# A change to a kernel

A Trainium2 kernel in raw Bass. Each change is traced through the code before it is run; then its result is given, and at the end why.

## The inputs

From the reference program:

~~~python
kernel_name = 'mk_flamingo_gated_d2_seqx_r8_73eee4'
~~~

The reference program's inputs, by name, type and shape:

~~~text
x: float32 [4, 256, 512]
ctx_4096: float32 [4, 64, 512]
mask_1x1xSxS2_ff0: float32 [1, 1, 256, 64]
g_xattn: float32 [2]
g_ffn: float32 [2]
L0_xattn_Wq: float32 [512, 4096]
L0_xattn_Wk: float32 [512, 512]
L0_xattn_Wv: float32 [512, 512]
L0_xattn_Wo: float32 [4096, 512]
L0_ffn_Wg: float32 [1376, 512]
L0_ffn_Wu: float32 [1376, 512]
L0_ffn_Wd: float32 [512, 1376]
L0_ffn_ag: float32 [1376]
L0_ffn_au: float32 [1376]
L0_ffn_ad: float32 [512]
L1_xattn_q_proj_w: float32 [4096, 512]
L1_xattn_k_proj_w: float32 [1024, 512]
L1_xattn_v_proj_w: float32 [1024, 512]
L1_xattn_o_proj_w: float32 [512, 4096]
L1_xattn_q_norm_w: float32 [128]
L1_xattn_k_norm_w: float32 [128]
L1_ffn_W_gate: float16 [1792, 512]
L1_ffn_W_up: float16 [1792, 512]
L1_ffn_W_down: float16 [512, 1792]
~~~

## The kernel

This version passes the check below. Parts that the changes do not touch are left out, as marked.

~~~python
from contextlib import ExitStack
import concourse.bass as bass
from concourse import mybir
F32 = mybir.dt.float32
F32R = mybir.dt.float32r
F16 = mybir.dt.float16
ALU = mybir.AluOpType
ACT = mybir.ActivationFunctionType
AX_X = mybir.AxisListType.X
P = 128
BATCH, SEQ, DM = 4, 256, 512
CTX = 64
HD = 128
HEADS = 32
KV0, KV1 = 4, 8
KC = DM // P
NT = BATCH * SEQ // P
TB = SEQ // P
# ... lines 19 to 31 left out
def flamingo_two_layers(nc, x, ctxT, mask, g_xattn, g_ffn, wq0, wk0, wv0, wo0, wg0T, wu0T, wd0T,
# ... lines 33 to 38 left out
    def f32(ap):
        return ap.bitcast(F32)
    with ctx:
# ... lines 42 to 110 left out
        vw_hi = sb(r1, "vw_hi", [P, 2, 2, 2, DM], F32R)
        vw_lo = sb(r1, "vw_lo", [P, 2, 2, 2, DM], F32R)
# ... lines 113 to 124 left out
        wk1_hi = sb(r1, "wk1_hi", [P, 2, KC, HD], F32R)
        wk1_lo = sb(r1, "wk1_lo", [P, 2, KC, HD], F32R)
# ... lines 127 to 132 left out
        p1T_hi = sb(r1, "p1T_hi", [P, 2, SEQ], F32R)
        p1T_lo = sb(r1, "p1T_lo", [P, 2, SEQ], F32R)
# ... lines 135 to 151 left out
        t1_bank, w1_bank, o1_bank, kv1_bank = bank_t[0], bank_t[1], bank_t[2], bank_o
# ... lines 153 to 156 left out
        s_x = [sem(f"x_loaded{i}") for i in range(NT)]
# ... lines 158 to 167 left out
        l_xn, l_tr, l_hi, l_lo = sem("ln_out_done"), sem("ln_transposed"), sem("ln_hi_done"), sem("ln_lo_done")
# ... lines 169 to 187 left out
        b_ss, b_var, b_rms = sem("b_q_ss"), sem("b_q_var"), sem("b_q_rms")
        b_s, b_cross, b_add, b_log, b_mask = sem("b_scores"), sem("b_q_k_lo"), sem("b_added"), sem("b_logit"), sem("b_masked")
        b_max, b_sub, b_exp = sem("b_max"), sem("b_sub"), sem("b_exp")
        b_sum, b_rec, b_norm = sem("b_sum"), sem("b_recip"), sem("b_norm")
        b_t, b_thi, b_tlo = sem("b_pT"), sem("b_pT_hi"), sem("b_pT_lo")
        b_w, b_whi, b_wlo = sem("b_vw"), sem("b_vw_hi"), sem("b_vw_lo")
        b_o, b_acc = sem("b_out"), sem("b_acc")
# ... lines 195 to 253 left out
        def chunk_wait(eng, k, per=0, it=0):
            eng.wait_ge(s_stage[k % RING], landed[k] + (it * (landed[k + per] - landed[k]) if per else 0))
# ... lines 256 to 265 left out
        def _(sp):
# ... lines 267 to 300 left out
            sp.wait_ge(s_out, 16 * NT)
        def ve_ln_stats(ve, k, b, x_ready):
            for t in (2 * b, 2 * b + 1):
                x_ready(t)
                ve.bn_stats(ln_stats[:, t, :], x_sb[:, t, :]).then_inc(l_stats, 1)
            for t in (2 * b, 2 * b + 1):
                ve.wait_ge(l_stats, NT * k + t + 1)
                ve.bn_aggr(ln_mv[:, t, :], ln_stats[:, t, :]).then_inc(l_mv, 1)
            ve.wait_ge(l_mv, NT * k + 2 * b + 2)
            ve.tensor_scalar(ln_var[:, 2 * b:2 * b + 2], ln_mv[:, 2 * b:2 * b + 2, 1], EPS, None,
                             ALU.add).then_inc(l_var, 1)
        def po_ln(po, k, b):
            po.wait_ge(l_var, BATCH * k + b + 1)
            po.tensor_tensor(ln_rstd[:, 2 * b:2 * b + 2], ln_var[:, 2 * b:2 * b + 2], neg_half[:, 0:2],
                             ALU.pow).then_inc(l_rstd, 1)
        def ve_ln_norm(ve, k, b):
            ve.wait_ge(l_rstd, BATCH * k + b + 1)
            if BATCH * k + b >= 2:
                ve.wait_ge(l_tr, NT * k + 2 * b - 2)
            for t in (2 * b, 2 * b + 1):
                ve.tensor_scalar(ln_out[:, t % 4, :], x_sb[:, t, :], ln_mv[:, t, 0:1], ln_rstd[:, t:t + 1],
                                 ALU.subtract, ALU.mult).then_inc(l_xn, 1)
        def pe_ln(pe, k, b, banks):
            for t in (2 * b, 2 * b + 1):
                pe.wait_ge(l_xn, NT * k + t + 1)
                for c in range(KC):
                    mm = pe.transpose(banks[t % 2][:, c * P:(c + 1) * P], ln_out[:, t % 4, c * P:(c + 1) * P], ident[:, :])
                mm.then_inc(l_tr, 1)
        def ac_ln(ac, k, b, banks):
            for t in (2 * b, 2 * b + 1):
                ac.wait_ge(l_tr, NT * k + t + 1)
                ac.activation(xT_hi[:, :, t * P:(t + 1) * P], banks[t % 2][:, :].rearrange("p (c n) -> p c n", c=KC),
                              ACT.Copy).then_inc(l_hi, 1)
        def ve_ln_lo(ve, k, b, banks):
            for t in (2 * b, 2 * b + 1):
                ve.wait_ge(l_hi, NT * k + t + 1)
                ve.tensor_tensor(xT_lo[:, :, t * P:(t + 1) * P], banks[t % 2][:, :].rearrange("p (c n) -> p c n", c=KC),
                                 f32(xT_hi[:, :, t * P:(t + 1) * P]), ALU.subtract).then_inc(l_lo, 1)
# ... lines 339 to 341 left out
        ln3_banks = (bank_a, bank_b)
        x_after = (lambda eng, t: eng.wait_ge(s_x[t], 16),
                   lambda eng, t: eng.wait_ge(a_acc, 4 * (KV0 * UNITS0 - BATCH + t // TB) + TB + t % TB + 1 + 2),
                   lambda eng, t: eng.wait_ge(F[0]["x"], t + 1),
                   lambda eng, t: eng.wait_ge(b_acc, 1 + 2 * BATCH * KV1 - NT + t + 1))
# ... lines 347 to 454 left out
        def pe_unit0(pe, g, i, last):
# ... lines 456 to 461 left out
            if last and i >= 14:
                if i == 14:
                    pe.wait_ge(a_exp, 4 * KV0 * UNITS0 + 2)
                else:
                    pe.wait_ge(l_lo, NT + 2)
# ... lines 467 to 494 left out
        def pe_attn0(pe):
# ... lines 496 to 499 left out
            pe_ln(pe, 0, 1, ln0_banks[1])
            pe_vT(pe, vT_bank[2], 2)
            pe.wait_ge(l_lo, 4)
            pe_k(pe, k_bank[0], 0)
            pe_ln(pe, 0, 2, ln0_banks[0])
            pe_vT(pe, vT_bank[0], 0)
            pe_ln(pe, 0, 3, ln0_banks[1])
            pe.wait_ge(l_lo, NT)
# ... lines 508 to 537 left out
        def split_hi(ac, dst, src, done):
            ac.activation(dst, src, ACT.Copy).then_inc(done, 1)
# ... lines 540 to 558 left out
        def ac_q(ac, g, blk):
            ac.wait_ge(a_q, per_g(UNITS0, g) + blk + 1)
            ac.activation(qT_hi[:, blk % 4, :], bank_a[:, :], ACT.Copy, scale=SCALE).then_inc(a_qhi, 1)
        def k_dst(t, n):
            if n < 2:
                return t[:, 2 * n:2 * n + 2, 0:SEQ]
            return t[:, :, SEQ:KVL0]
# ... lines 566 to 569 left out
        def ac_k(ac, g, step, bank, n):
            ac.wait_ge(a_k, per_g(3, g) + step + 1)
            ac.activation(k_dst(k_hi, n), k_src(bank, n), ACT.Copy).then_inc(a_khi, 1)
        def ac_vT(ac, g, step, bank, n):
            ac.wait_ge(a_vT, per_g(3, g) + step + 1)
            if n < 2:
                ac.activation(vT[:, 2 * n:2 * n + 2, 0:2, :], bank[:, :].rearrange("p (b t n) -> p b t n", b=2, t=2),
                              ACT.Copy).then_inc(a_vTc, 1)
            else:
                src = bank[:, 0:BATCH * CTX].rearrange("p (b r n) -> p b r n", b=BATCH, r=1)
                ac.activation(vT[:, :, 2, :].rearrange("p b (r n) -> p b r n", r=2),
                              src.broadcast_to([P, BATCH, 2, CTX]), ACT.Copy).then_inc(a_vTc, 1)
        def v_src(bank):
            return bank[:, 0:NCH0 * P].rearrange("p (t n) -> p t n", t=NCH0)
        def ac_v(ac, g, b, bank):
            ac.wait_ge(a_v, per_g(BATCH, g) + b + 1)
            ac.activation(v_hi[:, b, :, :], v_src(bank), ACT.Copy).then_inc(a_vhi, 1)
# ... lines 587 to 589 left out
        def ac_pT(ac, g, i, step, last):
            ac.wait_ge(a_t, per_g(3 * UNITS0, g) + 3 * i + step + 1)
            ac.activation(pT_hi[:, PT_ORDER[step], :], pT_bank_of(i, step, last)[:, :], ACT.Copy).then_inc(a_thi, 1)
        def ac_unit0(ac, g, i, last):
# ... lines 594 to 607 left out
            ac.activation(oT_hi[:, :], bank_o[:, :], ACT.Copy).then_inc(a_ohi, 1)
            if last and i == 13:
                ac.wait_ge(a_q, KV0 * UNITS0)
                ac_gu(ac, 0, 0, 0, 0, 0)
            if last and i >= 14:
                ac_ln(ac, 1, i - 14, ln1_banks)
                if i == 14:
                    ac_gu(ac, 0, 1, 1, 0, 0)
# ... lines 616 to 674 left out
        def ve_add0(ve, g, i, hh, c):
            t, j = TB * (i % 4) + c, 2 * hh + c
# ... lines 677 to 691 left out
        def ve_unit0(ve, g, i, last):
# ... lines 693 to 699 left out
            if last and i >= 14:
                ve_ln_norm(ve, 1, i - 14)
            ve.wait_ge(a_ohi, per_g(UNITS0, g) + i + 1)
            ve.tensor_tensor(oT_lo[:, :], bank_o[:, :], f32(oT_hi[:, :]), ALU.subtract).then_inc(a_olo, 1)
            if last and i >= 14:
                ve_ln_lo(ve, 1, i - 14, ln1_banks)
# ... lines 706 to 728 left out
            if last and i in (13, 14):
                ve_ln_stats(ve, 1, i - 13, lambda t: x_after[1](ve, t))
# ... lines 731 to 764 left out
        def po_dup(po, g, i):
            po.wait_ge(a_exp, per_g(4 * UNITS0, g) + 4 * i + 4 + 2)
            po.tensor_tensor(prob[:, i % 2, :, KVL0:NCH0 * P], prob[:, i % 2, :, SEQ:KVL0],
                             ones[:, 0:1].rearrange("p (j n) -> p j n", n=1).broadcast_to([P, 4, CTX]),
                             ALU.mult).then_inc(a_dup, 1)
        def po_unit0(po, g, i, last):
            if not (last and i + 2 >= UNITS0):
                po_dup(po, g, i + 2)
            if last and i >= 14:
                po_ln(po, 1, i - 14)
# ... lines 775 to 790 left out
        def steps(eng, nf, step):
            for half in range(2):
# ... lines 793 to 796 left out
                with eng.Fori(0, rounds) as it:
# ... lines 798 to 817 left out
        def pe_down(pe, n, m, ms):
# ... lines 819 to 823 left out
            for q in range(4):
                if f == 0 and half == 1:
                    pe.wait_ge(s["x"], q + 1)
                for k, (h, w) in enumerate(passes):
                    mm = pe.matmul(ffn_acc[q][:, :], t[h][:, par, q * P:(q + 1) * P], t[w][:, par, :],
                                   start=f == 0 and k == 0, stop=f == nf - 1 and k == len(passes) - 1)
                if f == nf - 1:
# ... lines 831 to 840 stand in the diff
                    pe_gu(pe, n, m + 1, ms + 1)
                if finish:
                    pe.wait_ge(F[n]["h_lo"], m + 1)
                    pe_ln(pe, *finish, (ffn_g[ms % 2], ffn_u[ms % 2]))
                if ms == 0:
                    x_done(pe)
                pe_down(pe, n, m, ms)
                if finish:
                    pe.wait_ge(l_lo, NT * finish[0] + 2 * finish[1] + 2)
            steps(pe, NFS[n], step)
        def ac_gu(ac, n, m, ms, it, per):
            t, s = ffn_t[n], F[n]
            k = ffn_at[n]["gu", ms]
            chunk_wait(ac, k, per, it)
            if ms >= 2:
                ac.wait_ge(s["up"], m - 1)
            ac.activation(t["gu_hi"][:, ms % 2], gu_view(slot(k) if n == 0 else slot16(k)),
                          ACT.Copy).then_inc(s["gu_hi"], 1)
        def ac_wd(ac, n, m, ms, it, per):
# ... lines 860 to 868 left out
            ac.activation(t["wd_hi"][:, ms % 2, :], (slot(k) if n == 0 else slot16(k))[:, 0:DM],
                          ACT.Copy).then_inc(s["wd_hi"], 1)
        def ac_silu(ac, n, m, ms):
# ... lines 872 to 877 left out
            ac.activation(t["h_hi"][:, ms % 2, :], t["h"][:, ms % 2, :], ACT.Copy).then_inc(s["h_hi"], 1)
        def ac_ffn(ac, n, x_done):
            total = 2 * NFS[n]
            x_done(ac)
            ac_wd(ac, n, 0, 0, 0, 0)
            ac_silu(ac, n, 0, 0)
            ac_gu(ac, n, 2, 2, 0, 0)
            ac_wd(ac, n, 1, 1, 0, 0)
            def step(m, ms, it, per):
                _, finish = ffn_ln(n, ms)
                if finish:
                    ac_ln(ac, *finish, (ffn_g[ms % 2], ffn_u[ms % 2]))
                if ms + 1 < total:
                    ac_silu(ac, n, m + 1, ms + 1)
                if ms + 3 < total:
                    ac_gu(ac, n, m + 3, ms + 3, it, per)
                if ms + 2 < total:
                    ac_wd(ac, n, m + 2, ms + 2, it, per)
                if n == 0 and ms == total - 3:
                    ac_wkv1(ac, 0, wk1_hi)
                if n == 0 and ms == total - 2:
                    ac_wq1(ac, 0, 0, 0)
                    ac_wq1(ac, 0, 0, 1)
                if n == 0 and ms == total - 1:
                    ac_wkv1(ac, 1, wv1_hi)
                    ac_wo1(ac, 0, 0, 0)
                    ac_wo1(ac, 0, 0, 1)
            steps(ac, NFS[n], step)
# ... lines 906 to 919 left out
        def ve_ffn_x(ve, n, half):
            t, s = ffn_t[n], F[n]
            for q in range(4):
# ... lines 923 to 929 left out
                    ve.wait_ge(s["scaled"], tile + 1)
                    ve.tensor_tensor(x_sb[:, tile, :], x_sb[:, tile, :], t["scaled"][:, q % 2, :],
                                     ALU.add).then_inc(s["x"], 1)
# ... lines 933 to 941 stand in the diff
                    ve_ln_lo(ve, *finish, (ffn_g[ms % 2], ffn_u[ms % 2]))
                if ms + 1 < 2 * nf:
                    ve_h(ve, n, m + 1, ms + 1)
                for k, b in begin:
                    ve_ln_stats(ve, k, b, lambda t: x_after[k](ve, t))
                for k, b in begin:
                    ve_ln_norm(ve, k, b)
                if ms % nf == nf - 1:
                    ve_ffn_x(ve, n, ms // nf)
            steps(ve, nf, step)
# ... lines 952 to 960 left out
        def po_ffn(po, n):
# ... lines 962 to 966 left out
            def step(m, ms, it, per):
# ... lines 968 to 971 left out
                if n == 0 and ms == total - 3:
                    po_wkv(po, wk1_hi, wk1_lo, b_wkv_hi, b_wkv_lo, 1)
# ... lines 974 to 981 left out
                for k, b in begin:
                    po_ln(po, k, b)
# ... lines 984 to 987 left out
        UNITS1 = 2 * BATCH
# ... lines 989 to 992 left out
        def nth(jj, i):
            return jj * UNITS1 + i
        def group(jj, i):
            return 2 * jj + i // BATCH
        def pe_q1(pe, jj, i, part):
            b = i % BATCH
            if b == 0:
                pe.wait_ge(b_wq_lo, group(jj, i) * 2 + part + 1)
            for hh in range(2):
                mm = project(pe, (bank_a, bank_b)[part][:, hh * SEQ:(hh + 1) * SEQ],
                             (lambda k: wq1_hi[:, part, k, hh * HD:(hh + 1) * HD],
                              lambda k: wq1_lo[:, part, k, hh * HD:(hh + 1) * HD]),
                             (lambda k: xT_hi[:, k, b * SEQ:(b + 1) * SEQ], lambda k: xT_lo[:, k, b * SEQ:(b + 1) * SEQ]))
            mm.then_inc(b_q, 1)
        def kq_moving(i, h, c, twice):
            k_at = (i // BATCH % 2 * BATCH + i % BATCH) * 2 * CTX
            q_at = K1 + twice * Q1 + h * SEQ + c * P
# ... lines 1010 to 1014 left out
        def pe_s1(pe, jj, i, part, first=False):
            n = 2 * nth(jj, i) + part
            if not first:
                pe.wait_ge(b_add, n)
            if part == 0 and i % BATCH == 0:
                pe.wait_ge(b_klo, group(jj, i) + 1)
            pe.wait_ge(b_qlo, n + 1)
            pe.wait_ge(b_q2, n + 1)
            for h in (2 * part, 2 * part + 1):
                for c in range(TB):
                    for lo, q in enumerate((q1T_hi, q1T_lo)):
# ... lines 1026 to 1031 stand in the diff
                pe.wait_ge(b_vlo, 2 * group(jj, i + 3) + 2)
            if i - 1 == KROW_UNIT and not last:
                pe.wait_ge(b_krs, jj + 2)
            if i - 1 in KT_UNITS and not last:
                pe.wait_ge(b_klo, 2 * jj + 3 + KT_UNITS.index(i - 1))
            for hp in range(2):
                for c in range(TB):
                    at = c * GH1 + 2 * hp
                    mm = pe.transpose(t1_bank[:, (hp * TB + c) * P:(hp * TB + c + 1) * P],
                                      prob1n[:, at:at + 2, :].rearrange("p a n -> p (a n)"), ident[:, :])
            mm.then_inc(b_t, 1)
        def pe_vw(pe, jj, n, h, first=False):
            if n % 2 == 0 and h % 2 == 0:
                if h == 0:
                    pe.wait_ge(b_vlo, jj * 4 + n + 2)
                pe.wait_ge(b_wo_lo, jj * 4 + n + h // 2 + 1)
            if not first:
                pe.wait_ge(b_wlo, jj * 32 + n * 8 + 2 * h)
            at = (h % 2) * CTX
            v = [t[:, n % 2].rearrange("p r n -> p (r n)")[:, at:at + 2 * CTX] for t in (v1_hi, v1_lo)]
# ... lines 1052 to 1065 stand in the diff
        def pe_krow(pe, pair, bank):
            pe.wait_ge(b_wkv_lo, 2 * pair + 1)
            for c in range(2):
                mm = project(pe, bank[:, c * 2 * HD:(c + 1) * 2 * HD],
                             (lambda k: cT_hi[:, k, c * P:(c + 1) * P], lambda k: cT_lo[:, k, c * P:(c + 1) * P]),
                             (lambda k: wk1_hi[:, :, k, :], lambda k: wk1_lo[:, :, k, :]))
# ... lines 1072 to 1082 left out
        def pe_unit1(pe, jj, i, last):
            ahead2, ahead3 = not (last and i + 2 >= UNITS1), not (last and i + 3 >= UNITS1)
            pe_p1T(pe, jj, i, last)
            if ahead2:
                pe_s1(pe, jj, i + 2, 0)
                pe_vw(pe, jj, i // 2 + 1, i % 2 * 2)
# ... lines 1089 to 1098 stand in the diff
            if i == V1_UNITS[0]:
                pe_v1(pe, 2 * jj + 1, 1, t1_bank)
            if not last:
                if i == V1_UNITS[1]:
                    pe_v1(pe, 2 * jj + 2, 0, t1_bank)
                if i == KROW_UNIT:
                    pe_krow(pe, jj + 1, t1_bank)
                if i in KT_UNITS:
                    pe_kT(pe, jj + 1, KT_UNITS.index(i), t1_bank)
# ... lines 1108 to 1113 stand in the diff
            pe_v1(pe, 0, 0, bank_s[0])
            pe_q1(pe, 0, 0, 0)
            pe.wait_ge(F[0]["x"], NT)
            pe_q1(pe, 0, 0, 1)
# ... lines 1118 to 1120 left out
            pe_vw(pe, 0, 0, 0, first=True)
            pe_ln(pe, 2, 2, ln2_banks)
            pe.wait_ge(b_klo, 2)
            pe_s1(pe, 0, 0, 0, first=True)
            pe_q1(pe, 0, 1, 0)
            pe_vw(pe, 0, 0, 1)
            pe_s1(pe, 0, 0, 1)
            pe_q1(pe, 0, 1, 1)
            pe.wait_ge(l_lo, 2 * NT + 6)
            pe_ln(pe, 2, 3, ln2_banks)
            pe_vw(pe, 0, 0, 2)
            pe_s1(pe, 0, 1, 0)
            pe_q1(pe, 0, 2, 0)
            pe_s1(pe, 0, 1, 1)
            pe_vw(pe, 0, 0, 3)
            pe_q1(pe, 0, 2, 1)
            pe.wait_ge(l_lo, 3 * NT)
# ... lines 1138 to 1145 stand in the diff
            ac.activation(q1T_hi[:, 2 * part:2 * part + 2, :], src, ACT.Copy).then_inc(b_qhi, 1)
# ... lines 1147 to 1155 stand in the diff
                yield rows, (n % 2, half ^ (h % 2), h // 2)
        def ac_vw(ac, jj, n, h):
            ac.wait_ge(b_w, jj * 16 + n * 4 + h + 1)
            for rows, (a, b, c) in vw_halves(n, h):
                ac.activation(vw_hi[rows, a, b, c, :], w1_bank[rows, :], ACT.Copy).then_inc(b_whi, 1)
        def s1_scores(part, r):
            return bank_ss[:, part:part + 2, :].rearrange("p c (h n) -> p c h n", h=2)[:, :, :, r * CTX:(r + 1) * CTX]
        def s1_logit(i, part):
            return logit[:, i % 2].rearrange("p (c h) n -> p c h n", c=TB)[:, :, 2 * part:2 * part + 2, :]
        def ac_cross(ac, jj, i, part, first=False):
            if part == 0 and not first:
                ac.wait_ge(b_exp, nth(jj, i) - 1)
            ac.wait_ge(b_s, 2 * nth(jj, i) + part + 1)
            ac.activation(s1_logit(i, part), s1_scores(part, 1), ACT.Copy).then_inc(b_cross, 1)
        def ac_exp1(ac, jj, i, first=False):
            ac.wait_ge(b_sub, nth(jj, i) + 1)
            if not first:
                ac.wait_ge(b_norm, nth(jj, i))
            ac.activation(prob1[:, :, :], logit[:, i % 2], ACT.Exp).then_inc(b_exp, 1)
# ... lines 1175 to 1177 left out
        def ac_krow(ac, pair, bank):
            rows = bank[:, :].rearrange("p (c w n) -> p c w n", c=2, w=2)
            ac.wait_ge(b_kr, pair + 1)
            ac.activation(k_row[:, :, :, :], rows, ACT.Copy)
            ac.activation(k_sq[:, :, :, :], rows, ACT.Square).then_inc(b_krs, 1)
        def ac_v1(ac, g, bank):
            ac.wait_ge(b_v, g + 1)
            for dst, src in v1_copies(v1_hi, bank[:, 0:BATCH * CTX]):
                ac.activation(dst, src, ACT.Copy).then_inc(b_vhi, 1)
# ... lines 1187 to 1207 left out
        def ac_unit1(ac, jj, i, last):
            ahead2, ahead3 = not (last and i + 2 >= UNITS1), not (last and i + 3 >= UNITS1)
            more, n = not (last and i >= BATCH), i // BATCH + 1
# ... lines 1211 to 1219 stand in the diff
            if i == WV_UNIT and not last:
                ac.wait_ge(b_v, 2 * jj + 2)
                ac_wkv1(ac, 2 * jj + 3, wv1_hi)
# ... lines 1223 to 1226 left out
            if ahead2:
                ac_vw(ac, jj, i // 2 + 1, i % 2 * 2)
            if not (last and i + 1 >= UNITS1):
                ac_exp1(ac, jj, i + 1)
            if ahead3:
                ac_q1(ac, jj, i + 3, 0)
# ... lines 1233 to 1236 left out
            if ahead2:
                ac_cross(ac, jj, i + 2, 1)
                ac_vw(ac, jj, i // 2 + 1, i % 2 * 2 + 1)
            if not last:
                if i == KROW_UNIT:
                    ac_krow(ac, jj + 1, t1_bank)
                if i in KT_UNITS:
                    ac_kT(ac, jj + 1, KT_UNITS.index(i), t1_bank)
            if i == V1_UNITS[0]:
                ac_v1(ac, 2 * jj + 1, t1_bank)
            if i == V1_UNITS[1] and not last:
# ... lines 1248 to 1253 stand in the diff
            ac.wait_ge(F[0]["x"], NT)
            ac_q1(ac, 0, 0, 0)
            ac_q1(ac, 0, 0, 1)
            ac_kT(ac, 0, 0, kv1_bank)
            ac_kT(ac, 0, 1, bank_s[1])
            ac_vw(ac, 0, 0, 0)
            ac_ln(ac, 2, 2, ln2_banks)
            ac_cross(ac, 0, 0, 0, first=True)
            ac_q1(ac, 0, 1, 0)
            ac_vw(ac, 0, 0, 1)
            ac_cross(ac, 0, 0, 1)
            ac_q1(ac, 0, 1, 1)
            ac_ln(ac, 2, 3, ln2_banks)
            ac_vw(ac, 0, 0, 2)
            ac_cross(ac, 0, 1, 0, first=True)
            ac_exp1(ac, 0, 0, first=True)
            ac_q1(ac, 0, 2, 0)
            ac_cross(ac, 0, 1, 1)
            ac_vw(ac, 0, 0, 3)
            ac_q1(ac, 0, 2, 1)
# ... lines 1274 to 1281 stand in the diff
        def ve_q1(ve, jj, i, part):
            ve.wait_ge(b_qhi, 2 * nth(jj, i) + part + 1)
# ... lines 1284 to 1292 stand in the diff
            ve.wait_ge(b_cross, n)
            for h in (2 * part, 2 * part + 1):
                for c in range(TB):
                    gram = s1_block(i, h, c)[:, P:2 * P]
                    at = place1(h, i)
                    mm = ve.scalar_tensor_tensor(out=gram, in0=gram, scalar=1.0, in1=ident[:, :], op0=ALU.mult,
                                                 op1=ALU.mult, accum_out=q_ss[:, c, at:at + 1])
            mm.then_inc(b_ss, 1)
            ve.tensor_tensor(s1_logit(i, part), s1_scores(part, 0), s1_logit(i, part), ALU.add).then_inc(b_add, 1)
            if part == 1:
                ve.wait_ge(b_ss, n)
                ve.tensor_scalar(q_var[:, :], q_ss[:, :, :].rearrange("p c h -> p (c h)"), 1.0 / HD, EPS, ALU.mult,
                                 ALU.add).then_inc(b_var, 1)
        def ve_log_max(ve, jj, i):
            ve.wait_ge(b_mask, nth(jj, i) + 1)
            ve.tensor_reduce(mx1[:, :], logit[:, i % 2], AX_X, ALU.max).then_inc(b_max, 1)
        def ve_rec1(ve, jj, i):
            n = nth(jj, i) + 1
            ve.wait_ge(b_exp, n)
            ve.tensor_reduce(sum1[:, :], prob1[:, :, :], AX_X, ALU.add).then_inc(b_sum, 1)
            ve.wait_ge(b_sum, n)
            ve.reciprocal(rinv1[:, :], sum1[:, :]).then_inc(b_rec, 1)
        def ve_vw(ve, jj, n, h):
            at = jj * 32 + n * 8 + 2 * h
            for half, (rows, (a, b, c)) in enumerate(vw_halves(n, h)):
                ve.wait_ge(b_whi, at + half + 1)
                ve.tensor_tensor(vw_lo[rows, a, b, c, :], w1_bank[rows, :], f32(vw_hi[rows, a, b, c, :]),
                                 ALU.subtract).then_inc(b_wlo, 1)
        def ve_add1(ve, jj, i, c):
            t = TB * (i % BATCH) + c
            ve.wait_ge(b_o, 2 * nth(jj, i) + c + 1)
            ve.scalar_tensor_tensor(out=x_sb[:, t, :], in0=o1_bank[:, :], scalar=tg[:, 1:2],
                                    in1=x_sb[:, t, :], op0=ALU.mult, op1=ALU.add).then_inc(b_acc, 1)
# ... lines 1326 to 1344 left out
                                    op1=ALU.subtract).then_inc(b_klo, 1)
        def ve_unit1(ve, jj, i, last):
            ahead2, ahead3 = not (last and i + 2 >= UNITS1), not (last and i + 3 >= UNITS1)
# ... lines 1348 to 1355 stand in the diff
            if not (last and i + 1 >= UNITS1):
                ve_rec1(ve, jj, i + 1)
# ... lines 1358 to 1365 stand in the diff
            if not last:
                if i == KROW_UNIT:
                    ve_kss(ve, jj + 1)
                if i == KROW_UNIT + 1:
                    ve_knorm(ve, jj + 1)
                if i in KT_UNITS:
                    ve_kT(ve, jj + 1, KT_UNITS.index(i), t1_bank)
            if i == V1_UNITS[0]:
                ve_v1(ve, 2 * jj + 1, t1_bank)
# ... lines 1375 to 1384 stand in the diff
            ve_v1(ve, 0, bank_s[0])
            ve_knorm(ve, 0)
            ve_q1(ve, 0, 0, 0)
            ve_ln_norm(ve, 2, 2)
            ve_q1(ve, 0, 0, 1)
            ve_kT(ve, 0, 0, kv1_bank)
            ve_kT(ve, 0, 1, bank_s[1])
            ve_vw(ve, 0, 0, 0)
            ve_ln_lo(ve, 2, 2, ln2_banks)
            ve_s1(ve, 0, 0, 0)
            ve_ln_stats(ve, 2, 3, lambda t: x_after[2](ve, t))
            ve_q1(ve, 0, 1, 0)
            ve_vw(ve, 0, 0, 1)
            ve_s1(ve, 0, 0, 1)
            ve_ln_norm(ve, 2, 3)
            ve_q1(ve, 0, 1, 1)
            ve_ln_lo(ve, 2, 3, ln2_banks)
            ve_vw(ve, 0, 0, 2)
            ve_log_max(ve, 0, 0)
            ve_s1(ve, 0, 1, 0)
            ve_rec1(ve, 0, 0)
            ve_q1(ve, 0, 2, 0)
            ve_s1(ve, 0, 1, 1)
            ve_vw(ve, 0, 0, 3)
            ve_q1(ve, 0, 2, 1)
# ... lines 1410 to 1417 stand in the diff
        def po_rms(po, jj, i):
            po_pow(po, q_rms[:, :], q_var[:, :], b_rms, b_var, nth(jj, i) + 1)
        def po_log_rms(po, jj, i):
            po.wait_ge(b_rms, nth(jj, i) + 1)
            po.wait_ge(b_add, 2 * nth(jj, i) + 2)
            po.tensor_tensor(logit[:, i % 2], logit[:, i % 2], wide(q_rms[:, :], CTX), ALU.mult).then_inc(b_log, 1)
        def po_log_mask(po, jj, i):
            po.wait_ge(b_log, nth(jj, i) + 1)
            m = mask_sb[:, :, :].rearrange("p c (h n) -> p c h n", h=1).broadcast_to([P, TB, GH1, CTX])
            l4 = logit[:, i % 2].rearrange("p (c h) n -> p c h n", c=TB)
            po.tensor_tensor(l4, l4, m, ALU.add).then_inc(b_mask, 1)
        def po_log_sub(po, jj, i):
            po.wait_ge(b_max, nth(jj, i) + 1)
            po.tensor_tensor(logit[:, i % 2], logit[:, i % 2], wide(mx1[:, :], CTX), ALU.subtract).then_inc(b_sub, 1)
        def po_norm1(po, jj, i, first=False):
            po.wait_ge(b_rec, nth(jj, i) + 1)
            if not first:
                po.wait_ge(b_t, nth(jj, i))
            po.tensor_tensor(prob1n[:, :, :], prob1[:, :, :], wide(rinv1[:, :], CTX), ALU.mult).then_inc(b_norm, 1)
# ... lines 1437 to 1444 left out
                     wo1_hi[:, 2 * part:2 * part + 2, :], b_wo_lo)
        def po_unit1(po, jj, i, last):
            ahead1, ahead2 = not (last and i + 1 >= UNITS1), not (last and i + 2 >= UNITS1)
# ... lines 1448 to 1455 stand in the diff
                po_wkv(po, wv1_hi, wv1_lo, b_wkv_hi, b_wkv_lo, 2 * jj + 4)
            if i % BATCH == 1 and more:
                po_wq1(po, jj, n, 1)
            if i % BATCH == 2 and more:
                po_wo1(po, jj, n, 1)
            if ahead1:
                po_norm1(po, jj, i + 1)
# ... lines 1463 to 1466 left out
            if ahead2:
                po_rms(po, jj, i + 2)
                po_log_rms(po, jj, i + 2)
            if i == KROW_UNIT and not last:
# ... lines 1471 to 1476 stand in the diff
            po_ln(po, 2, 3)
            po_rms(po, 0, 0)
            po_log_rms(po, 0, 0)
            po_log_mask(po, 0, 0)
            po_log_sub(po, 0, 0)
            po_norm1(po, 0, 0, first=True)
            po_rms(po, 0, 1)
            po_log_rms(po, 0, 1)
            po_log_mask(po, 0, 1)
# ... lines 1486 to 1493 stand in the diff
            po.memset(ones[:, :], 1.0).then_inc(s_half, 1)
            po.memset(ident[:, :], 0.0).then_inc(s_ident, 1)
# ... lines 1496 to 1499 left out
            po_ln(po, 0, 0)
# ... lines 1501 to 1503 left out
            for b in range(1, BATCH):
                po_ln(po, 0, b)
            po.wait_ge(l_xn, NT)
# ... lines 1507 to 1514 left out
        def _(ac):
# ... lines 1516 to 1521 left out
            ac_ln(ac, 0, 0, ln0_banks[0])
            ac_ln(ac, 0, 1, ln0_banks[1])
# ... lines 1524 to 1526 left out
            ac_ln(ac, 0, 2, ln0_banks[0])
            ac_wo(ac, 0, 0)
            ac_k(ac, 0, 1, k_bank[0], 0)
            ac_ln(ac, 0, 3, ln0_banks[1])
# ... lines 1531 to 1533 left out
            ac.activation(tg[:, :], gates[:, :], ACT.Tanh).then_inc(s_tg, 1)
            ac_k(ac, 0, 2, k_bank[1], 1)
            ac_vT(ac, 0, 2, vT_bank[1], 1)
# ... lines 1537 to 1543 stand in the diff
            ve.sem_inc(a_acc, 2)
            ve.sem_inc(a_olo, 1)
            def stats(b):
                ve_ln_stats(ve, 0, b, lambda t: x_after[0](ve, t))
            stats(0)
            ve_ln_norm(ve, 0, 0)
            stats(1)
            ve_ln_lo(ve, 0, 0, ln0_banks[0])
            ve_ln_norm(ve, 0, 1)
            stats(2)
            ve_ln_lo(ve, 0, 1, ln0_banks[1])
            ve_k(ve, 0, 0, k_bank[2], 2)
            stats(3)
            ve_ln_norm(ve, 0, 2)
            ve_ln_norm(ve, 0, 3)
            ve_ln_lo(ve, 0, 2, ln0_banks[0])
            ve_k(ve, 0, 1, k_bank[0], 0)
            ve_ln_lo(ve, 0, 3, ln0_banks[1])
# ... lines 1562 to 1565 left out
            ve.tensor_scalar(tgad[:, :], ad_row[:, :], tg[:, 2:3], None, ALU.mult).then_inc(F[0]["tgad"], 1)
            ve.wait_ge(s_ksc, 1)
            ve.wait_ge(F[0]["tgad"], 1)
# ... lines 1569 to 1582 stand in the diff
           L1_ffn_W_down):
    import numpy as np
    import concourse.bacc as bacc
# ... lines 1586 to 1593 left out
    arrays = {
        "x": np.asarray(x).reshape(BATCH * SEQ, DM),
        "ctxT": t(np.asarray(ctx_4096).reshape(BATCH * CTX, DM)),
        "mask": np.asarray(mask_1x1xSxS2_ff0).reshape(SEQ, CTX),
# ... lines 1598 to 1611 left out
    out = nc.dram_tensor("out_x", (BATCH * SEQ, DM), F32, kind="ExternalOutput").ap()
    flamingo_two_layers(nc, *aps, out)
    r = run_bass_kernel_spmd(nc, [arrays], core_ids=[0])
    return r.results[0]["out_x"].reshape(BATCH, SEQ, DM)
~~~

## The check

Each version is built for the chip and then run in the instruction-level simulator with its race detector on. The run must end, and the outputs must be finite and agree with the reference within bounds. A version can fail by a data race, a semaphore race, a deadlock, NaN or inf, wrong values, a read of memory that it has not written, or a refusal by the build. The simulator fills memory that was never written with NaN and refuses most reads of bytes that still belong to an earlier tile.

## Change 1, to the kernel above

~~~diff
--- before.py
+++ after.py
@@ -831,10 +831,13 @@
                     mm.then_inc(s["acc"], 1)
             if f != nf - 1:
                 mm.then_inc(s["down"], 1)
-        def pe_ffn(pe, n, x_done):
+        def pe_ffn(pe, n, x_done, after_first=lambda eng: None):
             k = 2 * n + 1
             pe.wait_ge(l_lo, NT * k + NT // 2)
+            if n == 1:
+                pe.wait_ge(b_add, 2 * BATCH * KV1)
             pe_gu(pe, n, 0, 0)
+            after_first(pe)
             def step(m, ms, it, per):
                 _, finish = ffn_ln(n, ms)
                 if ms + 1 < 2 * NFS[n]:
@@ -933,9 +936,10 @@
                 else:
                     ve.scalar_tensor_tensor(out=x_sb[:, tile, :], in0=ffn_acc[q][:, :], scalar=tg[:, 3:4],
                                             in1=x_sb[:, tile, :], op0=ALU.mult, op1=ALU.add).then_inc(s["x"], 1)
-        def ve_ffn(ve, n):
+        def ve_ffn(ve, n, after_first=lambda eng: None):
             nf = NFS[n]
             ve_h(ve, n, 0, 0)
+            after_first(ve)
             def step(m, ms, it, per):
                 begin, finish = ffn_ln(n, ms)
                 if finish:
@@ -1026,6 +1030,8 @@
                         mm = pe.matmul(s1_block(i, h, c), q[:, h, c * P:(c + 1) * P], kq_moving(i, h, c, lo),
                                        start=lo == 0, stop=lo == 1)
             mm.then_inc(b_s, 1)
+        p1T_even = (p1T_hi, p1T_lo)
+        p1T_odd = tuple(t[:, :, :, :].rearrange("p w c n -> p w (c n)")[:, :, 0:SEQ] for t in (wk1_hi, wk1_lo))
         def pe_p1T(pe, jj, i, last):
             pe.wait_ge(b_norm, nth(jj, i) + 1)
             if i - 1 in V1_UNITS and not (last and i > BATCH):
@@ -1052,14 +1058,14 @@
             for k, (a, w) in enumerate(((v[0], wo1_hi), (v[0], wo1_lo), (v[1], wo1_hi))):
                 mm = pe.matmul(w1_bank[:, :], a, w[:, h, :], start=k == 0, stop=k == 2)
             mm.then_inc(b_w, 1)
-        def pe_o1(pe, jj, i, c):
+        def pe_o1(pe, jj, i, c, buf=p1T_even):
             if c == 0:
                 pe.wait_ge(b_tlo, nth(jj, i) + 1)
                 if i % 2 == 0:
                     pe.wait_ge(b_wlo, jj * 32 + (i // 2) * 8 + 8)
             pe.wait_ge(b_acc, 2 * nth(jj, i) + c + 1)
             for hp in range(2):
-                for k, (p, w) in enumerate(((p1T_hi, vw_hi), (p1T_hi, vw_lo), (p1T_lo, vw_hi))):
+                for k, (p, w) in enumerate(((buf[0], vw_hi), (buf[0], vw_lo), (buf[1], vw_hi))):
                     mm = pe.matmul(o1_bank[:, :], p[:, hp, c * P:(c + 1) * P], w[:, i // 2 % 2, i % 2, hp, :],
                                    start=hp == 0 and k == 0, stop=hp == 1 and k == 2)
             mm.then_inc(b_o, 1)
@@ -1089,10 +1095,6 @@
             if ahead3:
                 pe_q1(pe, jj, i + 3, 0)
             pe_o1(pe, jj, i, 0)
-            if last and i >= 6:
-                if i == 7:
-                    pe.wait_ge(l_lo, 3 * NT + 2)
-                pe_ln(pe, 3, i - 6, ln3_banks)
             if ahead2:
                 pe_s1(pe, jj, i + 2, 1)
                 pe_vw(pe, jj, i // 2 + 1, i % 2 * 2 + 1)
@@ -1108,6 +1110,35 @@
             pe_o1(pe, jj, i, 1)
             if ahead3:
                 pe_q1(pe, jj, i + 3, 1)
+        def pe_tail1(pe, jj):
+            pe_p1T(pe, jj, 4, True)
+            pe_s1(pe, jj, 6, 0)
+            pe_vw(pe, jj, 3, 0)
+            pe_q1(pe, jj, 7, 0)
+            pe_o1(pe, jj, 4, 0)
+            pe_s1(pe, jj, 6, 1)
+            pe_vw(pe, jj, 3, 1)
+            pe_q1(pe, jj, 7, 1)
+            pe_s1(pe, jj, 7, 0)
+            pe_p1T(pe, jj, 5, True)
+            pe_o1(pe, jj, 4, 1)
+            pe_vw(pe, jj, 3, 2)
+            pe_s1(pe, jj, 7, 1)
+            pe_o1(pe, jj, 5, 0, p1T_odd)
+            pe_vw(pe, jj, 3, 3)
+            pe_o1(pe, jj, 5, 1, p1T_odd)
+            pe_ln(pe, 3, 0, ln3_banks)
+            pe_p1T(pe, jj, 6, True)
+            pe_o1(pe, jj, 6, 0)
+            pe.wait_ge(l_lo, 3 * NT + 2)
+            pe_ln(pe, 3, 1, ln3_banks)
+            pe_o1(pe, jj, 6, 1)
+        def pe_tail1_ffn(pe, jj):
+            pe_p1T(pe, jj, 7, True)
+        def pe_tail1_last(pe, jj):
+            for c in range(TB):
+                pe_o1(pe, jj, 7, c, p1T_odd)
+            pe.wait_ge(b_acc, 1 + 2 * BATCH * KV1)
         def pe_attn1(pe):
             pe.wait_ge(F[0]["h"], 2 * NF0 + 2)
             pe_krow(pe, 0, kv1_bank)
@@ -1138,8 +1169,9 @@
             with pe.Fori(0, KV1 // 2 - 1) as jj:
                 for i in range(UNITS1):
                     pe_unit1(pe, jj, i, False)
-            for i in range(UNITS1):
+            for i in range(BATCH):
                 pe_unit1(pe, KV1 // 2 - 1, i, True)
+            pe_tail1(pe, KV1 // 2 - 1)
         def ac_q1(ac, jj, i, part):
             src = (bank_a, bank_b)[part][:, :].rearrange("p (h n) -> p h n", h=2)
             ac.wait_ge(b_q, 2 * nth(jj, i) + part + 1)
@@ -1147,9 +1179,9 @@
             ac.wait_ge(b_qhi, 2 * nth(jj, i) + part + 1)
             ac.activation(q1T_2hi[:, 2 * part:2 * part + 2, :], f32(q1T_hi[:, 2 * part:2 * part + 2, :]), ACT.Copy,
                           scale=2.0).then_inc(b_q2, 1)
-        def ac_p1T(ac, jj, i):
+        def ac_p1T(ac, jj, i, buf=p1T_even):
             ac.wait_ge(b_t, nth(jj, i) + 1)
-            ac.activation(p1T_hi[:, :, :], t1_bank[:, :].rearrange("p (h n) -> p h n", h=2), ACT.Copy).then_inc(b_thi, 1)
+            ac.activation(buf[0][:, :, :], t1_bank[:, :].rearrange("p (h n) -> p h n", h=2), ACT.Copy).then_inc(b_thi, 1)
         def vw_halves(n, h):
             for half in range(2):
                 rows = slice(half * CTX, (half + 1) * CTX)
@@ -1211,9 +1243,6 @@
             ac_p1T(ac, jj, i)
             if ahead2:
                 ac_cross(ac, jj, i + 2, 0)
-            if last and i >= 6:
-                ac_gu(ac, 1, i - 6, i - 6, 0, 0)
-                ac_ln(ac, 3, i - 6, ln3_banks)
             if i == WK_UNIT and not last:
                 ac.wait_ge(b_kr, jj + 1)
                 ac_wkv1(ac, 2 * jj + 2, wk1_hi)
@@ -1248,6 +1277,28 @@
                 ac_v1(ac, 2 * jj + 2, t1_bank)
             if ahead3:
                 ac_q1(ac, jj, i + 3, 1)
+        def ac_tail1(ac, jj):
+            ac_p1T(ac, jj, 4)
+            ac_cross(ac, jj, 6, 0)
+            ac_vw(ac, jj, 3, 0)
+            ac_exp1(ac, jj, 5)
+            ac_q1(ac, jj, 7, 0)
+            ac_cross(ac, jj, 6, 1)
+            ac_vw(ac, jj, 3, 1)
+            ac_q1(ac, jj, 7, 1)
+            ac_cross(ac, jj, 7, 0)
+            ac_p1T(ac, jj, 5, p1T_odd)
+            ac_vw(ac, jj, 3, 2)
+            ac_exp1(ac, jj, 6)
+            ac_cross(ac, jj, 7, 1)
+            ac_gu(ac, 1, 0, 0, 0, 0)
+            ac_vw(ac, jj, 3, 3)
+            ac_ln(ac, 3, 0, ln3_banks)
+            ac_p1T(ac, jj, 6)
+            ac_gu(ac, 1, 1, 1, 0, 0)
+            ac_ln(ac, 3, 1, ln3_banks)
+            ac_exp1(ac, jj, 7)
+            ac_p1T(ac, jj, 7, p1T_odd)
         def ac_attn1(ac):
             ac_krow(ac, 0, kv1_bank)
             ac_v1(ac, 0, bank_s[0])
@@ -1274,8 +1325,9 @@
             with ac.Fori(0, KV1 // 2 - 1) as jj:
                 for i in range(UNITS1):
                     ac_unit1(ac, jj, i, False)
-            for i in range(UNITS1):
+            for i in range(BATCH):
                 ac_unit1(ac, KV1 // 2 - 1, i, True)
+            ac_tail1(ac, KV1 // 2 - 1)
         def wide(ap, n):
             a = ap.shape[1]
             return ap.rearrange("p (a n) -> p a n", n=1).broadcast_to([P, a, n])
@@ -1284,9 +1336,9 @@
             ve.tensor_tensor(q1T_lo[:, 2 * part:2 * part + 2, :],
                              (bank_a, bank_b)[part][:, :].rearrange("p (h n) -> p h n", h=2),
                              f32(q1T_hi[:, 2 * part:2 * part + 2, :]), ALU.subtract).then_inc(b_qlo, 1)
-        def ve_p1T(ve, jj, i):
+        def ve_p1T(ve, jj, i, buf=p1T_even):
             ve.wait_ge(b_thi, nth(jj, i) + 1)
-            ve.tensor_tensor(p1T_lo[:, :, :], t1_bank[:, :].rearrange("p (h n) -> p h n", h=2), f32(p1T_hi[:, :, :]),
+            ve.tensor_tensor(buf[1][:, :, :], t1_bank[:, :].rearrange("p (h n) -> p h n", h=2), f32(buf[0][:, :, :]),
                              ALU.subtract).then_inc(b_tlo, 1)
         def ve_s1(ve, jj, i, part):
             n = 2 * nth(jj, i) + part + 1
@@ -1348,8 +1400,6 @@
             if not (last and i + 1 >= UNITS1):
                 ve_log_max(ve, jj, i + 1)
             ve_p1T(ve, jj, i)
-            if last and i >= 6:
-                ve_ln_norm(ve, 3, i - 6)
             if ahead2:
                 ve_s1(ve, jj, i + 2, 0)
                 ve_vw(ve, jj, i // 2 + 1, i % 2 * 2)
@@ -1358,8 +1408,6 @@
             if ahead3:
                 ve_q1(ve, jj, i + 3, 0)
             ve_add1(ve, jj, i, 0)
-            if last and i >= 6:
-                ve_ln_lo(ve, 3, i - 6, ln3_banks)
             if ahead2:
                 ve_s1(ve, jj, i + 2, 1)
                 ve_vw(ve, jj, i // 2 + 1, i % 2 * 2 + 1)
@@ -1375,10 +1423,45 @@
             if i == V1_UNITS[1] and not last:
                 ve_v1(ve, 2 * jj + 2, t1_bank)
             ve_add1(ve, jj, i, 1)
-            if last and i in (5, 6):
-                ve_ln_stats(ve, 3, i - 5, lambda t: x_after[3](ve, t))
             if ahead3:
                 ve_q1(ve, jj, i + 3, 1)
+        def ve_tail1(ve, jj):
+            ve_log_max(ve, jj, 5)
+            ve_p1T(ve, jj, 4)
+            ve_s1(ve, jj, 6, 0)
+            ve_rec1(ve, jj, 5)
+            ve_vw(ve, jj, 3, 0)
+            ve_q1(ve, jj, 7, 0)
+            ve_s1(ve, jj, 6, 1)
+            ve_add1(ve, jj, 4, 0)
+            ve_vw(ve, jj, 3, 1)
+            ve_q1(ve, jj, 7, 1)
+            ve.wait_ge(b_var, nth(jj, 7))
+            ve_s1(ve, jj, 7, 0)
+            ve_p1T(ve, jj, 5, p1T_odd)
+            ve_log_max(ve, jj, 6)
+            ve_add1(ve, jj, 4, 1)
+            ve_vw(ve, jj, 3, 2)
+            ve_rec1(ve, jj, 6)
+            ve_s1(ve, jj, 7, 1)
+            ve_ln_stats(ve, 3, 0, lambda t: x_after[3](ve, t))
+            ve_add1(ve, jj, 5, 0)
+            ve_vw(ve, jj, 3, 3)
+            ve_ln_norm(ve, 3, 0)
+            ve_add1(ve, jj, 5, 1)
+            ve_ln_stats(ve, 3, 1, lambda t: x_after[3](ve, t))
+            ve_p1T(ve, jj, 6)
+            ve_ln_lo(ve, 3, 0, ln3_banks)
+            ve_ln_norm(ve, 3, 1)
+            ve_log_max(ve, jj, 7)
+            ve_add1(ve, jj, 6, 0)
+            ve_ln_lo(ve, 3, 1, ln3_banks)
+            ve_rec1(ve, jj, 7)
+            ve_add1(ve, jj, 6, 1)
+            ve_p1T(ve, jj, 7, p1T_odd)
+        def ve_tail1_last(ve, jj):
+            for c in range(TB):
+                ve_add1(ve, jj, 7, c)
         def ve_attn1(ve):
             ve_kss(ve, 0)
             ve_ln_stats(ve, 2, 2, lambda t: x_after[2](ve, t))
@@ -1410,8 +1493,9 @@
             with ve.Fori(0, KV1 // 2 - 1) as jj:
                 for i in range(UNITS1):
                     ve_unit1(ve, jj, i, False)
-            for i in range(UNITS1):
+            for i in range(BATCH):
                 ve_unit1(ve, KV1 // 2 - 1, i, True)
+            ve_tail1(ve, KV1 // 2 - 1)
         def po_pow(po, out_ap, in_ap, done, wait, value):
             po.wait_ge(wait, value)
             po.tensor_tensor(out_ap, in_ap, neg_half[:, 0:in_ap.shape[1]], ALU.pow).then_inc(done, 1)
@@ -1448,8 +1532,6 @@
             more, n = not (last and i >= BATCH), i // BATCH + 1
             if ahead1:
                 po_log_sub(po, jj, i + 1)
-            if last and i >= 6:
-                po_ln(po, 3, i - 6)
             if i == WK_UNIT and not last:
                 po_wkv(po, wk1_hi, wk1_lo, b_wkv_hi, b_wkv_lo, 2 * jj + 3)
             if i == WV_UNIT and not last:
@@ -1471,6 +1553,21 @@
                 po_pow(po, k_rms[:, :], k_var[:, :], b_krms, b_kvar, jj + 2)
             if ahead2:
                 po_log_mask(po, jj, i + 2)
+        def po_tail1(po, jj):
+            po_log_sub(po, jj, 5)
+            po_norm1(po, jj, 5)
+            po_rms(po, jj, 6)
+            po_log_rms(po, jj, 6)
+            po_log_mask(po, jj, 6)
+            po_log_sub(po, jj, 6)
+            po_norm1(po, jj, 6)
+            po_rms(po, jj, 7)
+            po_ln(po, 3, 0)
+            po_log_rms(po, jj, 7)
+            po_log_mask(po, jj, 7)
+            po_ln(po, 3, 1)
+            po_log_sub(po, jj, 7)
+            po_norm1(po, jj, 7)
         def po_attn1(po):
             po_pow(po, k_rms[:, :], k_var[:, :], b_krms, b_kvar, 1)
             po_ln(po, 2, 2)
@@ -1486,8 +1583,9 @@
             with po.Fori(0, KV1 // 2 - 1) as jj:
                 for i in range(UNITS1):
                     po_unit1(po, jj, i, False)
-            for i in range(UNITS1):
+            for i in range(BATCH):
                 po_unit1(po, KV1 // 2 - 1, i, True)
+            po_tail1(po, KV1 // 2 - 1)
         @block.gpsimd
         def _(po):
             po.memset(neg_half[:, :], -0.5).then_inc(s_half, 1)
@@ -1537,7 +1635,7 @@
             ac_attn0(ac)
             ac_ffn(ac, 0, lambda eng: eng.wait_ge(a_acc, 4 * KV0 * UNITS0 + 2))
             ac_attn1(ac)
-            ac_ffn(ac, 1, lambda eng: eng.wait_ge(b_acc, 1 + 2 * BATCH * KV1))
+            ac_ffn(ac, 1, lambda eng: eng.wait_ge(b_wlo, 8 * BATCH * KV1))
         @block.vector
         def _(ve):
             ve.sem_inc(b_acc, 1)
@@ -1569,14 +1667,14 @@
             ve_attn0(ve)
             ve_ffn(ve, 0)
             ve_attn1(ve)
-            ve_ffn(ve, 1)
+            ve_ffn(ve, 1, lambda eng: ve_tail1_last(eng, KV1 // 2 - 1))
         @block.tensor
         def _(pe):
             pe.wait_ge(s_ident, 2)
             pe_attn0(pe)
             pe_ffn(pe, 0, lambda eng: eng.wait_ge(a_acc, 4 * KV0 * UNITS0 + 2))
             pe_attn1(pe)
-            pe_ffn(pe, 1, lambda eng: eng.wait_ge(b_acc, 1 + 2 * BATCH * KV1))
+            pe_ffn(pe, 1, lambda eng: pe_tail1_last(eng, KV1 // 2 - 1), lambda eng: pe_tail1_ffn(eng, KV1 // 2 - 1))
 def kernel(x, ctx_4096, mask_1x1xSxS2_ff0, g_xattn, g_ffn, L0_xattn_Wq, L0_xattn_Wk, L0_xattn_Wv, L0_xattn_Wo,
            L0_ffn_Wg, L0_ffn_Wu, L0_ffn_Wd, L0_ffn_ag, L0_ffn_au, L0_ffn_ad, L1_xattn_q_proj_w, L1_xattn_k_proj_w,
            L1_xattn_v_proj_w, L1_xattn_o_proj_w, L1_xattn_q_norm_w, L1_xattn_k_norm_w, L1_ffn_W_gate, L1_ffn_W_up,
~~~

### Trace

1. The hunks, in order.
- `pe_ffn`: adds a wait `b_add >= 2 * BATCH * KV1` for n == 1 and a hook `after_first` behind the first `pe_gu`.
- `ve_ffn`: adds the same kind of hook behind `ve_h(ve, n, 0, 0)`.
- `p1T_even`/`p1T_odd`: two buffer pairs. The odd pair is a view of `wk1_hi`/`wk1_lo`.
- `pe_o1`, `ac_p1T`, `ve_p1T`: take `buf`.
- `pe_unit1`, `ac_unit1`, `ve_unit1`, `po_unit1`: lose their `last and i >= 6` (and `i in (5, 6)`) LayerNorm pieces.
- `pe_tail1`, `ac_tail1`, `ve_tail1`, `po_tail1`: units 4 to 7 of the last pair, written out; unit 7's output goes to the FFN hooks. The last pair's loops stop at `range(BATCH)`.
- ACT's FFN wait changes from `b_acc` to `b_wlo >= 8 * BATCH * KV1`; the hooks are passed on VectorE and TensorE.

2. Shape of the odd buffer. `wk1_hi` is `[P, 2, KC, HD]` = [128, 2, 4, 128]. The view `p w (c n)` is [128, 2, 512], and `[:, :, 0:SEQ]` gives [128, 2, 256], equal to `p1T_hi`. Both are F32R. Each matmul slice `p[:, hp, c*P:(c+1)*P]` is a unit-step [128, 128]. The new operands are legal.

3. Does anyone still use `wk1` in the last pair? Its loader is under `if i == WK_UNIT and not last`, and `pe_krow(pe, jj + 1, ...)` is under `not last`. The last krow read is in trip jj = 2 of the Fori. PE increments `b_kr` behind it, ACT's `ac_krow` waits on `b_kr`, and the first odd write is ACT's `ac_p1T(5)`, behind a `b_t` that PE raises later. VectorE's odd write waits on `b_thi`. Ordered.

4. Reuse of the p1T pairs and of `t1_bank`. On PE, `pe_o1(4,0)` waits `b_tlo` before `pe_p1T(5)`, `pe_o1(5,0)` before `pe_p1T(6)`, and `pe_o1(6,0)` before `pe_p1T(7)`, so each transpose finds VectorE finished with the bank. Even is rewritten for unit 6 after `pe_o1(4,1)`, odd for unit 7 after `pe_o1(5,1)`. The Trainium skill states that MATMULs complete in program order, so the `b_t` increment covers the earlier readers.

5. `o1_bank`. `pe_o1` waits `b_acc >= 2*nth + c + 1`; `ve.sem_inc(b_acc, 1)` supplies the extra one. For unit 5, c = 0, nth = 29, the value is 59 = 1 + 58, all adds through unit 4. VectorE's order has 4,0; 4,1; 5,0; 5,1; 6,0; 6,1. Agrees.

6. Does anything disappear in units 4 to 7? For i = 3 the ordinary unit does s1(5), q1(6) and vw n = 2, h = 2 and 3. The tail does s1(6), s1(7), q1(7) and vw n = 3, h = 0..3. On GpSimd, `po_unit1(3)` gives norm(4) and mask(5), and the tail begins with `po_log_sub(5)`. `more` is false for last i >= 4, so no weight work is dropped there.

7. Softmax chain. ACT's `ac_cross(7, 0)` needs `b_exp >= 30`, and `ac_exp1(5)` (nth 29, the 30th) precedes it. `ve.wait_ge(b_var, nth(jj, 7))` is 31, the units through 6, whose `ve_s1(6,1)` came earlier. `q_var` is rewritten at `ve_s1(7,1)`, after `ve_rec1(6)`, which waits `b_exp` of unit 6 and hence `po_rms(6)`. `q_rms` is rewritten by `po_rms(7)` behind `po_log_mask(6)`, which waits on `b_log`. Closed.

8. LayerNorm 3 in `bank_a`/`bank_b`. q1(7) is read out of these banks by ACT and VectorE; `pe_s1(7, part)` waits `b_qlo` and `b_q2` for both parts before `pe_ln(3,0)`. `pe_ln(3,1)` follows `l_lo >= 3*NT + 2` = 26. Ordered.

9. `pe_ffn` for n = 1. `b_add` counts two per unit. There are BATCH*KV1 = 32 units (4 pairs of 8), so 64 = `2 * BATCH * KV1`. Reached by `ve_s1(7,1)`. `l_lo >= 8*3 + 4` = 28 is reached after `ve_ln_lo(3,1)`. Both hold.

10. Can ACT's new wait `b_wlo >= 8 * BATCH * KV1` be met? The constant is 8 * 4 * 8 = 256. `ve_vw` increments `b_wlo` once per entry of `vw_halves`, whose loop `for half in range(2)` holds one yield, so 2 per call. Calls per pair: n = 0..3, h = 0..3, that is 16, or 32 increments. Check against the base `at = jj * 32 + n * 8 + 2 * h`: same 32 per pair.

11. Number of pairs: `Fori(0, KV1 // 2 - 1)` gives jj = 0, 1, 2, and the last is jj = 3. Total 4 * 32 = 128. By units: one `ve_vw` pair per unit is 4 increments, 32 units, 128. The prologue supplies n = 0 of jj = 0 and the tail ends with jj = 3, n = 3, h = 3: at = 96 + 24 + 6 = 126, plus 2 = 128. The largest `pe_o1` wait is 3*32 + 3*8 + 8 = 128, the same.

12. Could another increment supply 128 more? Some VectorE lines are left out, but `pe_vw` waits `b_wlo >= jj*32 + n*8 + 2*h` so as to reuse `w1_bank`, and the passing kernel's guards mean something only if no other increments of `b_wlo` can meet them in place of `ve_vw`'s. The printed producer is `ve_vw` alone. The value stops at 128.

13. What stops. ACT ends `ac_tail1`, enters `ac_ffn(1)` and stands at `x_done(ac)`, before `ac_wd` and `ac_silu`. VectorE finishes `ve_tail1` and enters `ve_h(ve, 1, 0, 0)`, which needs ACT's silu output; the hook `ve_tail1_last` sits behind it. PE, in `pe_tail1_last`, does `pe_o1(7,0)` and cannot pass the later `b_acc` waits without VectorE's add. No engine can raise `b_wlo` again: even a freed `ve_tail1_last` only raises `b_acc`. So the run cannot end.

14. Other places before the stall. The first `pe_gu(1,0)` banks and the memory of FFN 1's buffers are in lines left out, so a race there is neither shown nor excluded; the `b_add` wait points to the score banks being released. The traced reuse in steps 3 to 8 is ordered.

15. Forecast: the attention tail runs, then ACT waits for 256 on a semaphore that reaches 128. This holds on every schedule. A deadlock is expected.

Verdict before the run: it deadlocks (chance of passing: 3 in 100).

### Result

The version deadlocked.

~~~text
DeadlockException: Deadlock detected!
simulate(): machine quiescent with 23 timeline(s) still parked — deadlock:
  core 0 I-1106: parked on SemWait { wait: SyncWait { sync_type: semaphore, id: 124, ant_name: Some("ln_var_done"), wait_mode: sem_ge_imm, wait_value: Some(15), wait_reg: None }, receive_overhead_ns: 35 }
  core 0 I-11788: parked on SemWait { wait: SyncWait { sync_type: semaphore, id: 218, ant_name: Some("b_acc"), wait_mode: sem_ge_imm, wait_value: Some(64), wait_reg: None }, receive_overhead_ns: 29 }
  core 0 I-3078: parked on SemWait { wait: SyncWait { sync_type: semaphore, id: 216, ant_name: Some("b_vw_lo"), wait_mode: sem_ge_imm, wait_value: Some(256), wait_reg: None }, receive_overhead_ns: 4 }
[cut]
~~~

## Trying a fix

Steps 10, 11 and 13 found this fault: `b_vw_lo` 256 is ACT's `x_done` wait, against a total of 128; `b_acc` 64 is PE at `pe_o1(7, 1)`; `ln_var_done` 15 is GpSimd at `po_ln(3, 2)`. Both others need VectorE, which needs ACT; the threshold must be 128.

~~~diff
--- before.py
+++ after.py
@@ -1636,5 +1636,5 @@
             ac_ffn(ac, 0, lambda eng: eng.wait_ge(a_acc, 4 * KV0 * UNITS0 + 2))
             ac_attn1(ac)
-            ac_ffn(ac, 1, lambda eng: eng.wait_ge(b_wlo, 8 * BATCH * KV1))
+            ac_ffn(ac, 1, lambda eng: eng.wait_ge(b_wlo, 4 * BATCH * KV1))
         @block.vector
         def _(ve):
~~~

`4 * BATCH * KV1` is 128, reached by the last `ve_vw`, which precedes `ve_h` on VectorE. ACT can then run its silu, `ve_h` completes, and the hook raises `b_acc` to 64 and 65. The wait still covers every `w1_bank` read and the weight reads of `pe_vw`. The remaining risk is that FFN 1's buffers, placed in left-out lines, overlap operands that unit 7's `pe_o1` still reads, a race the stall would have hidden. Chance of passing: 85 in 100.

The patched version passed the check.

The pass confirms that the count reaches 128 and shows no race over FFN 1's buffers in the simulator; the patched version was not run on a chip. The patch cures the fault and gives up nothing of the change, since ScalarE may still start before unit 7's adds. That VectorE needs ACT, like the silu in the forecast, was a guess at `ve_h`'s left-out body. No other place needs mending.

## Why change 1 failed

A wait for at least a count can pass only if the increments issued before it, or free to run beside it, add up to at least that count. Here the total follows from the printed `ve_vw` and its base `jj * 32 + n * 8 + 2 * h`. Before the change, ScalarE waited for `b_acc` at 1 + 64 = 65, which was met because all adds ran before VectorE's FFN. A chip would be harmed too: the Trainium skill page on debugging hangs lists unsatisfiable semaphore waits as a cause of hangs.

The trace in hindsight. The forecast before the run was right. Steps 10 and 11 decided it and hold. Step 12 partly argued from what guards mean, with VectorE lines left out; the parked wait bears out that the target is not reached, and the pass bears out that half of it is. Step 13 took `ve_h`'s need for the silu output from left-out lines; the parked PE fits it, since unit 7's first add never came. Step 3's `b_kr` increment also lies in left-out lines. Step 14's doubt about FFN memory was not settled by the failure; the patched version's pass, with the same buffers, speaks against a race in the simulator only.

To carry over. When a change replaces a semaphore wait by one on another semaphore, total every increment of the new semaphore over prologue, loops and tail that does not itself stand behind that wait, and compare it with the constant.
